# A change to a kernel

A Trainium2 kernel in raw Bass. Each change is traced through the code before it is run; then its result is given, and at the end why.

## The inputs

From the reference program:

~~~python
kernel_name = 'mk_flamingo_gated_d2_seqx_r4_4bfe82'
~~~

The reference program's inputs, by name, type and shape:

~~~text
x: float32 [4, 1024, 256]
ctx_1024: float32 [4, 77, 256]
mask_BxS2_bf0: bool [4, 77]
g_xattn: float32 [2]
g_ffn: float32 [2]
L0_xattn_Wq_c: float32 [256, 256]
L0_xattn_bq_c: float32 [256]
L0_xattn_Wk_s: float32 [256, 256]
L0_xattn_bk_s: float32 [256]
L0_xattn_Wv_s: float32 [256, 256]
L0_xattn_bv_s: float32 [256]
L0_xattn_Wq_s: float32 [256, 256]
L0_xattn_bq_s: float32 [256]
L0_xattn_Wk_c: float32 [256, 256]
L0_xattn_bk_c: float32 [256]
L0_xattn_Wv_c: float32 [256, 256]
L0_xattn_bv_c: float32 [256]
L0_xattn_Wg: float32 [256, 512]
L0_xattn_bg: float32 [256]
L0_ffn_Wr: float32 [256, 8]
L0_ffn_Wi: float32 [8, 256, 256]
L0_ffn_Wo: float32 [8, 256, 256]
L1_xattn_W: float32 [256, 256]
L1_xattn_b: float32 [256]
L1_ffn_w1_w: float32 [1024, 256]
L1_ffn_w1_s: float32 [1024]
L1_ffn_w2_w: float32 [1024, 256]
L1_ffn_w2_s: float32 [1024]
L1_ffn_h1_w: float32 [1024, 1024]
L1_ffn_h1_s: float32 [1024]
L1_ffn_h2_w: float32 [1024, 1024]
L1_ffn_h2_s: float32 [1024]
L1_ffn_w3_w: float32 [256, 1024]
L1_ffn_w3_s: float32 [256]
~~~

## The kernel

This version passes the check below. Parts that the changes do not touch are left out, as marked.

~~~python
from contextlib import ExitStack
import numpy as np
import concourse.bass as bass
from concourse import mybir
F32 = mybir.dt.float32
F32R = mybir.dt.float32r
BF16 = mybir.dt.bfloat16
I32 = mybir.dt.int32
U8 = mybir.dt.uint8
U16 = mybir.dt.uint16
ALU = mybir.AluOpType
ACT = mybir.ActivationFunctionType
X = mybir.AxisListType.X
P = 128
B, S, D, L = 4, 1024, 256, 77
KC = D // P
JT = S // P
NT = B * JT
G = 4
NG = NT // G
GN = G * P
E = 8
HID = 1024
HC = HID // P
BL = B * L
NW = (2 * KC + 2 * HC) * HID + HC * D
SLICE = 2048
REST_SLICES = (NW - HC * HID) // SLICE
NCHECK = NW // SLICE
EPS = 1e-5
FAR = -3.0e38
TAKEN = 3.0e38
SCALE = float(D) ** -0.5
LP = 96
COLS = ["bk_s", "bq_s", "bv_s", "bv_c", "bq_c", "bk_c", "b1"]
ROWS = ["bv_s", "bg", "bv_c"]
REST = ["w1", "w2", "w3", "h1"]
AW = ["Wk_sT", "Wq_sT", "Wv_sT", "W1T", "Wq_c", "Wk_c", "Wv_cT", "WgT0", "WgT1"]
EXPERTS_AFTER = {0: (0, 1), 1: (2, 3), 2: (4, 5), 3: (6,), 4: (7,)}
TILE_BEFORE = (0, 2, 4, 5, 6, 7, 8, 9)
XUPD_A = NT
STATS_A = 2 * B + B
UP_A = NT
def program(nc, d):
    ctx = ExitStack()
    with ctx:
        base = -(-nc.sbuf_base // 32) * 32
        room = {"x": (0, 32768), "small": (32768, 40960), "weights": (40960, 131072),
                "work": (131072, 212800)}
        cursor = {k: v[0] for k, v in room.items()}
        bytes_of = {U8: 1, U16: 2, BF16: 2}
        def place(region, name, shape, dt=F32, at=None):
            size = int(np.prod(shape[1:])) * bytes_of.get(dt, 4)
            size = -(-size // 32) * 32
            start = cursor[region] if at is None else at
            assert start + size <= room[region][1], (name, start + size)
            cursor[region] = start + size
            return nc.alloc_sbuf_tensor_at(name, shape, dt, offset=base + start)
        def sem(name):
            return ctx.enter_context(nc.semaphore(name))
        x = place("x", "x_residual", [P, NT, D])
        ident = place("small", "identity", [P, P])
        stat = place("small", "ln_stats", [P, JT, 6])
        agg = place("small", "ln_aggregate", [P, JT, 2])
        mv = place("small", "ln_mean_var", [P, NT, 2])
        veps = place("small", "ln_var_eps", [P, NT])
        rstd = place("small", "ln_rstd", [P, NT])
        eps_t = place("small", "eps", [P, JT])
        half_t = place("small", "minus_half", [P, JT])
        graw = place("small", "gates_raw", [P, 4])
        gt = place("small", "gates_tanh", [P, 4])
        gh = place("small", "gate_half", [P, 1])
        cols = place("small", "bias_columns", [P, len(COLS), KC])
        sc1 = place("small", "mlp_scales", [P, 4, HC])
        sc3 = place("small", "mlp_out_scale", [P, D])
        nmc = place("small", "neg_max_c", [P, G])
# ... lines 77 to 88 left out
        KT = place("weights", "keys_T", [P, KC, BL])
        QT = place("weights", "queries_T", [P, KC, BL])
        VV = place("weights", "values_and_gate", [LP, B, 2 * D])
        IT = place("weights", "interpolation_T", [LP, S])
# ... lines 93 to 106 left out
        SS = place("weights", "sub2char_and_gate", [LP, B, 2 * D])
# ... lines 108 to 118 left out
        for into, t in ((mlp_f, h2_raw), (mlp_r, h2_round)):
            into["h2"] = t[:].rearrange("p (k c) -> p k c", k=HC)
        assert n_h2 * 4 <= wi_at - h2_at and n_rest % SLICE == 0 and n_h2 % SLICE == 0
        wk = room["work"][0]
        rows = place("work", "bias_rows", [1, len(ROWS), D])
# ... lines 124 to 131 left out
        VT = place("work", "values_T", [P, KC, BL])
# ... lines 133 to 166 left out
        EC = place("work", "probs_c", [P, G, L], at=aw_at)
        PT = place("work", "probs_c_T", [LP, GN])
# ... lines 169 to 179 left out
        xd = place("work", "x_norm_d", [P, G, D], at=ha_at - G * D * 4)
        assert dead_at + G * D * 4 <= ha_at and dead_at <= ha_at - G * D * 4
        hb_f = place("work", "hidden_b", [P, HC, GN], at=hb_at)
        ha_h = place("work", "hidden_a_high", [P, HC, GN], F32R)
# ... lines 184 to 191 left out
        ps = ctx.enter_context(nc.psum_tensor("psum", [P, 8, 512], F32))
# ... lines 193 to 249 left out
        fin = sem("both_ways_in_psum")
        th_r = sem("gate_tanh_ready")
        dif_r = sem("both_ways_subtracted")
# ... lines 253 to 292 left out
        lo_r = sem("hidden_low_ready")
        d4_ps = sem("mlp_output_in_psum")
        def col(name, m):
            return cols[:, COLS.index(name), m:m + 1]
        def row(name):
            return rows[:, ROWS.index(name), :]
        def wa(name):
            return aw[:, AW.index(name)]
        def of(t, i, *rest):
            return t[:, bass.ds(i, 1)].rearrange("p o c -> p (o c)")
        class Steps:
            def __init__(self, eng, s):
                self.eng, self.s, self.start, self.n = eng, s, 0, 0
            def mark(self, ins):
                ins.then_inc(self.s, 1)
                self.n += 1
            def wait(self, back=0):
                self.eng.wait_ge(self.s, self.start + self.n - back)
            def link(self, ins):
                self.mark(ins)
                self.wait()
            def enter(self, i, per):
                self.first = self.start + self.n
                self.start, self.n, self.per = self.first + i * per, 0, per
            def leave(self, passes):
                assert self.n == self.per, (self.n, self.per)
                self.start, self.n = self.first + passes * self.per, 0
        def weave(c, tile, step):
            k = 0
            for i, f in enumerate(step):
                if i in TILE_BEFORE:
                    tile(c - 1, k)
                    k += 1
                f(c)
            assert k == JT
        def sum_banks(b, j):
            return (j % 2, 2 + j % 2) if not isinstance(b, int) else (2, 3)
        def d_bank(c, first):
            return (4 if first else 2) + 2 * (c % 2)
        def pair_of(i):
            return 2 * (i // E) + i % 2, i % E // 2
        block = ctx.enter_context(nc.Block())
        @block.sync
        def _(sp):
            sp.dma_start(ctxT[:], d["ctxT"]).then_inc(ctx_in, 16)
            for t, n in ((cols, "cols"), (ident, "ident"), (rows, "rows"), (ctxr, "ctx"),
                         (maskT, "maskT"), (wr, "Wr"), (sc1, "scales")):
                sp.dma_start(t[:], d[n]).then_inc(small_in, 16)
            sp.dma_start(graw[:], d["gates"].partition_broadcast(P)).then_inc(small_in, 16)
            sp.dma_start(sc3[:], d["w3_s"].partition_broadcast(P)).then_inc(small_in, 16)
            sp.wait_ge(aw1_in, 16)
            for b in range(B):
                if b == 1:
                    sp.dma_start(wi[:], d["Wi"]).then_inc(exp_in, 16)
                    sp.dma_start(wo[:], d["Wo"]).then_inc(exp_in, 16)
                sp.dma_start(x[:, b * JT:(b + 1) * JT, :], d["x"][b].rearrange("(p j) c -> p j c", p=P)
                             ).then_inc(x_in[b], 16)
            sp.wait_ge(fin, NT)
            sp.wait_ge(th_r, NT)
            sp.wait_ge(xupd, NT)
            for i, examined in enumerate((0, 1, 4, 7)):
                if i:
                    sp.wait_ge(ck_r, examined)
                rows_k = SLICE // HID
                sp.dma_start(h2_part[:].rearrange("p (k c) -> p k c", k=rows_k),
                             d["h2"][:, i * rows_k:(i + 1) * rows_k, :]).then_inc(part_in, 16)
                if i == 0:
                    for n in REST:
                        sp.dma_start(mlp_f[n], d[n]).then_inc(rest_in, 16)
            sp.wait_ge(y_ps, 4 * NT)
            sp.dma_start(mlp_f["h2"], d["h2"]).then_inc(h2_in, 16)
            with sp.Fori(0, NG) as n:
                sp.wait_ge(xupd, XUPD_A + G + n * G)
                src = x[:, bass.ds(n * G, G), :]
# ... lines 367 to 369 left out
        N_SMALL = 9 * 16
        N_FIRST = 4
        @block.tensor
        def _(pe):
            mm = pe.matmul
            def transposes(src, slot, done):
                for k in range(KC):
                    last = pe.transpose(ps[:, slot, k * P:(k + 1) * P], src[:, k * P:(k + 1) * P], ident[:])
                last.then_inc(done, 1)
# ... lines 379 to 417 left out
            def expert(e):
                if e == 0:
                    pe.wait_ge(exp_in, 32)
                    pe.wait_ge(map_v, 6)
                if e >= 4:
                    pe.wait_ge(ex_l, e - 3)
                for m in range(KC):
                    for k in range(KC):
                        last = mm(ps[:, e % 4, m * D:(m + 1) * D], wi[:, k, e, m * P:(m + 1) * P], wo[:, k, e, :],
                                  start=(k == 0), stop=(k == KC - 1))
                last.then_inc(ex_ps, 1)
            def a_turn(c, q):
                for j in range(q * G, (q + 1) * G):
                    pe.wait_ge(xn_r, c * JT + (j + 1))
                    if j >= 2:
                        pe.wait_ge(xT_r, c * JT + (j - 1))
                    transposes(xn[:, j, :], 4 + j % 2, tp)
            def a_back_scores(c):
                pe.wait_ge(xT_r, (c + 1) * JT)
                pe.wait_ge(map_b, 2 * c + 2)
                for h in range(2):
                    for k in range(KC):
                        last = mm(ps[0:L, 6 + h, :], A2b[:, k, :], xnT[:, k, h * 512:(h + 1) * 512],
                                  start=(k == 0), stop=(k == KC - 1))
                last.then_inc(s2_ps, 1)
            def a_scores_T(c):
                for h in range(2):
                    for k in range(KC):
                        last = mm(ps[0:L, 4 + h, :], A1b[:, k, :], xnT[:, k, h * 512:(h + 1) * 512],
                                  start=(k == 0), stop=(k == KC - 1))
                    last.then_inc(s1_ps, 1)
            def a_scores(c):
                pe.wait_ge(s1_s, 2 * c + 2)
                for j in range(JT):
                    last = pe.transpose(ps[:, 4 + j // G, (j % G) * L:(j % G + 1) * L],
                                        s1s[:, j * P:(j + 1) * P], ident[0:L, 0:L])
                    if j % G == G - 1:
                        last.then_inc(s1b_ps, 1)
            def a_probs_back_T(c):
                pe.wait_ge(p2_r, 2 * c + 2)
                for j in range(JT):
                    last = pe.transpose(ps[:, 6 + j // G, (j % G) * L:(j % G + 1) * L],
                                        P2[:, j * P:(j + 1) * P], ident[0:L, 0:L])
                    if j % G == G - 1:
                        last.then_inc(p2t_ps, 1)
            def a_pool(c):
                pe.wait_ge(p2t_v, 2 * c + 2)
                for j in range(JT):
                    last = mm(ps[0:L, 6, 0:D], P2T[:, j, :], xn[:, j, :], start=(j == 0), stop=(j == JT - 1))
                last.then_inc(r2_ps, 1)
            def a_pooled_T(c):
                pe.wait_ge(r2_v, c + 1)
                for k in range(KC):
                    last = pe.transpose(ps[:, 7, k * L:(k + 1) * L], r2n[:, k * P:(k + 1) * P], ident[0:L, 0:L])
                last.then_inc(t2_ps, 1)
            def a_sub2char(c):
                pe.wait_ge(t2_v, c + 1)
                for m in range(KC):
                    for k in range(KC):
                        last = mm(ps[:, 7, m * L:(m + 1) * L], wa("Wv_cT")[:, k, m * P:(m + 1) * P], t2T[:, k, :],
                                  start=(k == 0), stop=(k == KC - 1))
                last.then_inc(st_ps, 1)
                for k in range(KC):
                    mm(ps[0:L, 6, 0:D], t2T[:, k, :], wa("Wv_cT")[:, k, :], start=(k == 0), stop=False)
                mm(ps[0:L, 6, 0:D], ones[0:1, 0:L], row("bv_c"), start=False, stop=True).then_inc(so_ps, 1)
            def a_probs_T(c):
                for q in range(2):
                    pe.wait_ge(e1n, c * JT + (q + 1) * G)
                    for j in range(G):
                        last = pe.transpose(ps[0:L, 4 + q, j * P:(j + 1) * P], E1[:, q * G + j, :], ident[:])
                    last.then_inc(p1t_ps, 1)
            def a_sub2char_gate(c):
                pe.wait_ge(st_v, 2 * c + 2)
                for m in range(KC):
                    last = mm(ps[0:L, 7, 0:D], sT[:, m, :], wa("WgT1")[:, m, :], start=(m == 0), stop=(m == KC - 1))
                last.then_inc(sg_ps, 1)
            def a_sum(b, j):
                if j == 0:
                    pe.wait_ge(p1t_v, 2 * b + 2)
                    pe.wait_ge(so_v, b + 1)
                    pe.wait_ge(sg_v, b + 1)
                if isinstance(b, int):
                    pe.wait_ge(dif_r, b * JT + j)
                elif j >= 2:
                    pe.wait_ge(dif_r, b * JT + (j - 1))
                t = slice(j * P, (j + 1) * P)
                first, second = sum_banks(b, j)
                mm(ps[:, first, :], P1T[:, t], of(VV, b), start=True, stop=False)
                mm(ps[:, first, D:2 * D], IT[:, t], SS[:, bass.ds(b, 1), D:2 * D].rearrange("p o c -> p (o c)"),
                   start=False, stop=True)
                mm(ps[:, second, 0:D], IT[:, t], SS[:, bass.ds(b, 1), 0:D].rearrange("p o c -> p (o c)"),
                   start=True, stop=True).then_inc(fin, 1)
            steps = [lambda c: a_turn(c, 0), lambda c: a_turn(c, 1), a_back_scores, a_scores_T, a_scores,
                     a_probs_back_T, a_pool, a_pooled_T, a_sub2char, a_probs_T, a_sub2char_gate]
            pe.wait_ge(map_v, 6)
            for k, f in enumerate(steps):
                f(0)
                for e in EXPERTS_AFTER.get(k, ()):
                    expert(e)
            pe.wait_ge(ex_l, E)
            pe.wait_ge(it_in, 16)
            pe.wait_ge(zero_ready, 4)
            with pe.Fori(1, B) as c:
                weave(c, a_sum, steps)
                pe.wait_ge(dif_r, c * JT)
            def b_turn(g, s, tiles, before):
                if before is not None:
                    pe.wait_ge(xupc, 1 + G * before)
                for j in tiles:
                    pe.wait_ge(xn_r, NT + 1 + j + G * g)
                    pe.wait_ge(xT_r, NT - 1 + j + G * g)
                    transposes(xn[:, s * G + j, :], j % 2, tp)
            def b_route_T(g, s):
                pe.wait_ge(xT_r, NT + G + G * g)
                n = 0
                for k in range(KC):
                    for a, c in ((xTh, wrh), (xTl, wrh), (xTh, wrl)):
                        last = mm(ps[0:E, 0, :], c[:, k, :], a[:, s, k, :], start=(n == 0), stop=(n == 3 * KC - 1))
                        n += 1
                last.then_inc(rt_ps, 1)
            def b_route(g):
                if not isinstance(g, int):
                    pe.compute_val(g + 1)
                pe.wait_ge(const_ready, 4)
                pe.wait_ge(rt_s, g + 1)
                for j in range(G):
                    last = pe.transpose(ps[:, 1, j * E:(j + 1) * E], lgT[:, j * P:(j + 1) * P], ident[0:E, 0:E])
                last.then_inc(rb_ps, 1)
            def b_experts(g, s, i):
                j, pair = pair_of(i)
                pe.wait_ge(y_free, 1 + i + 4 * G * g)
                n = 0
                for k in range(KC):
                    for a, c in ((xTh, wexp_h), (xTh, wexp_l), (xTl, wexp_h)):
                        last = mm(ps[:, 4 + i % 4, :], a[:, s, k, j * P:(j + 1) * P],
                                  c[:, k, pair * 2 * D:(pair + 1) * 2 * D],
                                  start=(n == 0), stop=(n == 3 * KC - 1))
                        n += 1
                last.then_inc(y_ps, 1)
            def c_turn(c, before):
                if before is not None:
                    pe.wait_ge(xupc, 1 + G * before)
                for j in range(G):
                    pe.wait_ge(xnc_r, 1 + j + G * c)
                    if j >= 2:
                        pe.wait_ge(xTc_r, G * c + (j - 1))
                    transposes(xnc[:, j, :], 2 + j % 2, tpc)
            def c_project(c):
                pe.wait_ge(xTc_r, G * c + G)
                for m in range(KC):
                    for k in range(KC):
                        last = mm(ps[:, 2 + m, :], wa("W1T")[:, k, m * P:(m + 1) * P], xcT[:, k, :],
                                  start=(k == 0), stop=(k == KC - 1))
                    last.then_inc(xp_ps, 1)
            def c_scores_T(c, b):
                pe.wait_ge(yb_r, b + 1)
                pe.wait_ge(xp_r, 2 * c + 2)
                for k in range(KC):
                    last = mm(ps[0:L, 2, :], yTb[:, k, :], xpT[:, k, :], start=(k == 0), stop=(k == KC - 1))
                last.then_inc(sc_ps, 1)
            def c_scores(c):
                pe.wait_ge(sc_s, c + 1)
                for j in range(G):
                    last = pe.transpose(ps[:, 3, j * L:(j + 1) * L], scT[:, j * P:(j + 1) * P], ident[0:L, 0:L])
                last.then_inc(sb_ps, 1)
            def c_probs_T(c):
                pe.wait_ge(ec_r, G * c + G)
                for j in range(G):
                    last = pe.transpose(ps[0:L, 2, j * P:(j + 1) * P], EC[:, j, :], ident[:])
                last.then_inc(pt_ps, 1)
            def c_attend(c, b, routed):
                pe.wait_ge(pt_r, c + 1)
                if routed is not None:
                    pe.wait_ge(lg_r, routed + 1)
                for j in range(G):
                    mm(ps[:, j, 0:D + 1], PT[:, j * P:(j + 1) * P], of(yk, b), start=True, stop=True
                       ).then_inc(o_ps, 1)
            def bc_pass(g, s, c, b, before, ahead):
                steps = {}
                if ahead:
# ... lines 598 to 600 left out
                    steps[9] = [lambda: b_route(g + 1)]
                if c is not None:
                    steps[5] = [lambda: c_turn(c, None if ahead else before)]
                    steps[7] = [lambda: c_project(c)]
                    steps[8] = [lambda: c_scores_T(c, b)]
                    steps.setdefault(9, []).append(lambda: c_scores(c))
                    steps[11] = [lambda: c_probs_T(c)]
                    steps[13] = [lambda: c_attend(c, b, g + 1 if ahead else None)]
                for i in range(G * E // 2):
                    b_experts(g, s, i)
                    if c is None and i % 2 == 0:
                        a_sum(B - 1, i // 2)
                    for step in steps.get(i, ()):
                        step()
# ... lines 615 to 618 left out
            pe.wait_ge(dif_r, NT)
            with pe.Fori(0, NG // 2 - 1) as i:
                bc_pass(2 * i + 1, 1, 2 * i, i, 2 * i, True)
                bc_pass(2 * i + 2, 0, 2 * i + 1, i, 2 * i + 1, True)
# ... lines 623 to 627 left out
            def stage_d(short):
                if short:
                    w = mlp_r
                    xT, ha, hb = (xdT_h, xdT_l), (ha_h, ha_l), (hb_h, hb_l)
                else:
                    w = mlp_f
                    xT, ha, hb = (xdT_f,), (ha_f,), (hb_f,)
                def product(o, stationary, moving, last_k, n_k, k):
                    parts = [(a, b) for a in stationary for b in moving]
                    for i, (a, b) in enumerate(parts):
                        last = mm(o, a, b, start=(k == 0 and i == 0), stop=(k == n_k - 1 and i == len(parts) - 1))
                    return last
                def turn(n):
                    for j in range(G):
                        pe.wait_ge(xn_r, 2 * NT + 1 + j + G * n)
                        pe.wait_ge(xT_r, 2 * NT - 1 + j + G * n)
                        transposes(xd[:, j, :], j % 2, tp)
                def hidden_ready(n, layer, k):
                    if short:
                        pe.wait_ge(lo_r, 3 * HC * n + HC * layer + k + 1)
                    elif layer == 0:
                        pe.wait_ge(h_r, HC * n + k + 1)
                    else:
                        pe.wait_ge(g_r, 2 * HC * n + HC * (layer - 1) + k + 1)
                def group(n, ahead, first=False):
# ... lines 653 to 657 left out
                    for c in range(HC):
                        a = d_bank(c, first)
                        if c >= 2:
                            pe.wait_ge(h_r, HC * n + c - 1)
                        elif not first:
                            pe.wait_ge(up_r, UP_A + G * n - 2 + 2 * c)
                        for name, bank in (("w1", a), ("w2", a + 1)):
# ... lines 665 to 667 left out
                        last.then_inc(d1_ps, 1)
                        if first and c in chain:
                            chain[c]()
                    if first:
                        pe.wait_ge(h_r, HC)
                        pe.wait_ge(xupc, 1 + NT)
                    for layer, (name, src) in enumerate((("h1", ha), ("h2", hb))):
                        if short and layer:
                            pe.wait_ge(h2_rd, n_h2 // SLICE)
                        for c in range(HC):
# ... lines 678 to 686 left out
                    for j in range(G):
                        if j == 2 and ahead:
                            turn(n + 1)
                        for k in range(HC):
# ... lines 691 to 696 left out
                group(0, True, first=True)
                with pe.Fori(1, NG - 1) as n:
                    group(n, True)
                group(NG - 1, False)
            pe.wait_ge(fl_r, 1)
            long = pe.value_load(flag[:].bitcast(I32))
            with pe.If(long == 0):
                stage_d(True)
            with pe.Else():
                pe.wait_ge(again_in, 16 * (len(REST) + 1))
                stage_d(False)
        @block.scalar
        def _(act):
# ... lines 710 to 718 left out
            def expert(e):
                act.wait_ge(ex_ps, e + 1)
                act.activation(wexp_h[:, :, e * D:(e + 1) * D],
                               ps[:, e % 4, :].rearrange("p (m c) -> p m c", m=KC), ACT.Copy).then_inc(ex_h, 1)
            def a_turn(c, q):
                for j in range(q * G, (q + 1) * G):
                    act.wait_ge(tp, c * JT + (j + 1))
                    act.activation(xnT[:, :, j * P:(j + 1) * P],
                                   ps[:, 4 + j % 2, 0:D].rearrange("p (k c) -> p k c", k=KC), ACT.Copy
                                   ).then_inc(xT_r, 1)
            def a_scores_T(c):
                for h in range(2):
                    act.wait_ge(s1_ps, 2 * c + h + 1)
                    act.activation(s1s[:, h * 512:(h + 1) * 512], ps[0:L, 4 + h, :], ACT.Identity,
                                   bias=c1b[:, 0:1]).then_inc(s1_s, 1)
            def a_exp_back(c):
                act.wait_ge(s2_b, c + 1)
                for h in range(2):
                    act.activation(P2[:, h * 512:(h + 1) * 512], ps[0:L, 6 + h, :], ACT.Exp, bias=mx2[:, 2:3],
                                   scale=1.0, accum_out=rs2[:, h:h + 1]).then_inc(p2_r, 1)
            def a_exp(c):
                for j in range(JT):
                    if j % G == 0:
                        act.wait_ge(nm_r, 2 * c + (j // G + 1))
                    act.activation(E1[:, j, :], ps[:, 4 + j // G, (j % G) * L:(j % G + 1) * L], ACT.Exp,
                                   bias=nm1[:, j:j + 1], scale=1.0, accum_out=rs1[:, j:j + 1]).then_inc(e1_r, 1)
            def a_probs_T(c):
                for q in range(2):
                    act.wait_ge(p1t_ps, 2 * c + (q + 1))
                    act.activation(P1T[0:L, q * GN:(q + 1) * GN], ps[0:L, 4 + q, :], ACT.Copy).then_inc(p1t_v, 1)
            def a_sum(b, j):
                q = j % 2
                act.wait_ge(fin, b * JT + (j + 1))
                if j >= 2:
                    act.wait_ge(up_r, b * JT + (j - 1))
                first, second = sum_banks(b, j)
                act.activation(ssb[:, q, :], ps[:, second, 0:D], ACT.Copy).then_inc(ss_r, 1)
                act.activation(th[:, q, :], ps[:, first, D:2 * D], ACT.Tanh, scale=0.5).then_inc(th_r, 1)
            def nothing(c):
                pass
            steps = [lambda c: a_turn(c, 0), lambda c: a_turn(c, 1), nothing, a_scores_T, a_exp_back,
                     a_exp, nothing, nothing, nothing, a_probs_T, nothing]
            for k, f in enumerate(steps):
# ... lines 762 to 764 left out
                for e in EXPERTS_AFTER.get(k, ()):
                    expert(e)
            with act.Fori(1, B) as c:
                weave(c, a_sum, steps)
            def examine(raw, column, before):
                low = raw.bitcast(U16).rearrange("p (n h) -> p n h", h=2)[:, :, 0:1]
                act.activation(dump[:], low.rearrange("p n o -> p (n o)"), ACT.Copy,
                               accum_out=lowsum[:, bass.ds(column, 1)]).then_inc(ck_r, 1)
                act.wait_ge(ck_r, before + 1)
            def rest_slice(i, before):
                part = slice(i * SLICE, (i + 1) * SLICE) if isinstance(i, int) else bass.ds(i * SLICE, SLICE)
                examine(rest_raw[:, part], i, before)
                act.activation(rest_round[:, part], rest_raw[:, part], ACT.Copy).then_inc(rd_r, 1)
            def h2_slice(i, before):
                act.wait_ge(part_in, 16 * i + 16)
                examine(h2_part[:], REST_SLICES + i, before)
            def b_high(g, s, tiles):
                for j in tiles:
                    act.wait_ge(tp, NT + 1 + j + G * g)
                    act.activation(xTh[:, s, :, j * P:(j + 1) * P],
                                   ps[:, j % 2, 0:D].rearrange("p (k c) -> p k c", k=KC), ACT.Copy
                                   ).then_inc(xh_r, 1)
            def b_logits(g):
                act.wait_ge(rt_ps, g + 1)
                act.activation(lgT[:], ps[0:E, 0, :], ACT.Copy).then_inc(rt_s, 1)
            def b_exp(g):
                act.wait_ge(lg_r, g + 1)
                act.activation(pex[:], lsub[:], ACT.Exp).then_inc(ee_r, 1)
            def c_turn(c):
                for j in range(G):
                    act.wait_ge(tpc, 1 + j + G * c)
                    act.activation(xcT[:, :, j * P:(j + 1) * P],
                                   ps[:, 2 + j % 2, 0:D].rearrange("p (k c) -> p k c", k=KC), ACT.Copy).then_inc(xTc_r, 1)
            def c_project(c):
                for m in range(KC):
                    act.wait_ge(xp_ps, 2 * c + m + 1)
                    act.activation(xpT[:, m, :], ps[:, 2 + m, :], ACT.Relu, bias=col("b1", m)).then_inc(xp_r, 1)
            def c_scores_T(c, b):
                act.wait_ge(sc_ps, c + 1)
                act.wait_ge(yb_r, b + 1)
                act.activation(scT[:], ps[0:L, 2, :], ACT.Identity, bias=mcolb[:, 0:1]).then_inc(sc_s, 1)
            def c_exp(c):
                act.wait_ge(mc_r, c + 1)
                for j in range(G):
                    act.activation(EC[:, j, :], ps[:, 3, j * L:(j + 1) * L], ACT.Exp, bias=nmc[:, j:j + 1],
                                   scale=1.0).then_inc(ec_r, 1)
            def c_probs_T(c):
                act.wait_ge(pt_ps, c + 1)
                act.activation(PT[0:L, :], ps[0:L, 2, :], ACT.Copy).then_inc(pt_r, 1)
            def bc_pass(g, s, c, b):
                if g is not None:
                    b_high(g, s, range(G))
                if c is not None:
                    c_turn(c)
                if g is not None:
                    b_logits(g)
                if c is not None:
                    c_project(c)
                    c_scores_T(c, b)
                    c_exp(c)
                    c_probs_T(c)
                if g is not None:
                    b_exp(g)
            bc_pass(0, 0, None, None)
            a_sum(B - 1, 0)
            b_high(1, 1, (0, 1))
            a_sum(B - 1, 1)
            b_high(1, 1, (2, 3))
            a_sum(B - 1, 2)
            b_logits(1)
            for j in (3, 4, 5):
                a_sum(B - 1, j)
            b_exp(1)
            a_sum(B - 1, 6)
            a_sum(B - 1, 7)
            act.wait_ge(zero_ready, 5)
            with act.Fori(0, NG // 2 - 1) as i:
                bc_pass(2 * i + 2, 0, 2 * i, i)
                h2_slice(i, 3 * i)
# ... lines 844 to 854 left out
            def stage_d(short):
                def turn(n):
                    for j in range(G):
                        act.wait_ge(tp, 2 * NT + 1 + j + G * n)
                        dst, done = (xdT_h, xh_r) if short else (xdT_f, xT_r)
                        act.activation(dst[:, :, j * P:(j + 1) * P],
                                       ps[:, j % 2, 0:D].rearrange("p (k c) -> p k c", k=KC), ACT.Copy
                                       ).then_inc(done, 1)
                def high(c, full, part, ready, count):
                    if short:
                        act.wait_ge(ready, count)
                        act.activation(part[:, c, :], full[:, c, :], ACT.Copy).then_inc(hi_r, 1)
                def group(n, ahead, first=False):
                    chain = {0: lambda: c_scores_T(NG - 1, B - 1), 2: lambda: c_exp(NG - 1),
                             4: lambda: c_probs_T(NG - 1)}
                    for c in range(HC):
                        act.wait_ge(d1_ps, HC * n + c + 1)
                        act.activation(ha_f[:, c, :], ps[:, d_bank(c, first), :], ACT.Silu,
                                       scale=sc1[:, 0, c:c + 1]).then_inc(sil_r, 1)
                        if first and c in chain:
                            chain[c]()
                        if c >= 1:
# ... lines 877 to 888 left out
                group(0, True, first=True)
                with act.Fori(1, NG - 1) as n:
                    group(n, True)
                group(NG - 1, False)
            act.wait_ge(fl_r, 1)
            long = act.value_load(flag[:].bitcast(I32))
            with act.If(long == 0):
                stage_d(True)
            with act.Else():
                act.wait_ge(rd_r, REST_SLICES)
                act.wait_ge(h2_rd, n_h2 // SLICE)
# ... lines 900 to 903 left out
        def _(dve):
            st = Steps(dve, dstep)
            def wait_alone(s, value):
                if not isinstance(value, int):
                    dve.compute_val(value)
                dve.wait_ge(const_ready, 3)
                dve.wait_ge(s, value)
            def steps_alone():
                wait_alone(st.s, st.start + st.n)
            def measure(tile, k):
                st.mark(dve.bn_stats(stat[:, k, :], of(x, tile)))
            def aggregate(t0, n, k, done):
                steps_alone()
                for j in range(n):
                    st.mark(dve.bn_aggr(agg[:, k + j, :], stat[:, k + j, :]))
                steps_alone()
                dve.tensor_copy(mv[:, bass.ds(t0, n), :], agg[:, k:k + n, :]).then_inc(done, 1)
            def normalise(tile, dst, done=xn_r):
                dve.tensor_scalar(dst, of(x, tile), mv[:, bass.ds(tile, 1), 0:1].rearrange("p o c -> p (o c)"),
                                  rstd[:, bass.ds(tile, 1)], ALU.subtract, ALU.mult).then_inc(done, 1)
# ... lines 924 to 946 left out
            def batch_stats(b):
                dve.wait_ge(x_in[b], 16)
                for j in range(JT):
                    measure(b * JT + j, j)
                aggregate(b * JT, JT, 0, stats)
# ... lines 952 to 964 left out
            def expert(e):
                dve.wait_ge(ex_h, e + 1)
                dve.tensor_tensor(wexp_l[:, :, e * D:(e + 1) * D], ps[:, e % 4, :].rearrange("p (m c) -> p m c", m=KC),
                                  wexp_h[:, :, e * D:(e + 1) * D].bitcast(F32), ALU.subtract).then_inc(ex_l, 1)
            dve.wait_ge(map_v, 6)
            def a_start(c):
                st.mark(dve.tensor_copy(c1b[:], c1[:, bass.ds(c, 1)]))
                st.wait()
                dve.tensor_copy(A1b[:], A1[:, :, bass.ds(c * L, L)]).then_inc(map_b, 1)
                dve.tensor_copy(A2b[:], A2[:, :, bass.ds(c * L, L)]).then_inc(map_b, 1)
                for j in range(JT):
                    normalise(c * JT + j, xn[:, j, :])
            def a_max_back(c):
                dve.wait_ge(s2_ps, c + 1)
                st.link(dve.tensor_reduce(mx2[:, 0:1], ps[0:L, 6:8, :], mybir.AxisListType.XY, ALU.max))
                st.link(dve.tensor_scalar(mx2[:, 1:2], mx2[:, 0:1], c2[:, bass.ds(c, 1)], None, ALU.add))
                dve.tensor_tensor(mx2[:, 2:3], c2[:, bass.ds(c, 1)], mx2[:, 1:2], ALU.subtract).then_inc(s2_b, 1)
            def a_max(c):
                for q in range(2):
                    dve.wait_ge(s1b_ps, 2 * c + (q + 1))
                    dve.tensor_reduce(nm1[:, q * G:(q + 1) * G],
                                      ps[:, 4 + q, 0:G * L].rearrange("p (j c) -> p j c", j=G), X, ALU.max,
                                      negate=True).then_inc(nm_r, 1)
            def a_probs_back_T(c):
                for q in range(2):
                    dve.wait_ge(p2t_ps, 2 * c + (q + 1))
                    dve.tensor_copy(P2T[:, q * G:(q + 1) * G, :],
                                    ps[:, 6 + q, 0:G * L].rearrange("p (j c) -> p j c", j=G)).then_inc(p2t_v, 1)
                st.link(dve.tensor_tensor(rs2[:, 2:3], rs2[:, 0:1], rs2[:, 1:2], ALU.add))
                st.link(dve.reciprocal(rs2[:, 3:4], rs2[:, 2:3]))
            def a_pool(c):
                for q in range(2):
                    dve.wait_ge(e1_r, c * JT + (q + 1) * G)
                    st.link(dve.reciprocal(ri1[:, q * G:(q + 1) * G], rs1[:, q * G:(q + 1) * G]))
                    for j in range(q * G, (q + 1) * G):
                        dve.tensor_scalar(E1[:, j, :], E1[:, j, :], ri1[:, j:j + 1], None, ALU.mult).then_inc(e1n, 1)
                dve.wait_ge(r2_ps, c + 1)
                dve.tensor_scalar(r2n[:], ps[0:L, 6, 0:D], rs2[:, 3:4], None, ALU.mult).then_inc(r2_v, 1)
            def a_pooled_T(c):
                dve.wait_ge(t2_ps, c + 1)
                dve.tensor_copy(t2T[:], ps[:, 7, 0:KC * L].rearrange("p (k c) -> p k c", k=KC)).then_inc(t2_v, 1)
            def a_sub2char(c):
                dve.wait_ge(st_ps, c + 1)
                for m in range(KC):
                    dve.tensor_scalar(sT[:, m, :], ps[:, 7, m * L:(m + 1) * L], col("bv_c", m), None, ALU.add
                                      ).then_inc(st_v, 1)
                dve.wait_ge(so_ps, c + 1)
                dve.tensor_scalar(SS[0:L, bass.ds(c, 1), 0:D].rearrange("p o c -> p (o c)"), ps[0:L, 6, 0:D],
                                  gh[0:L, 0:1], None, ALU.mult).then_inc(so_v, 1)
            def a_sub2char_gate(c):
                dve.wait_ge(sg_ps, c + 1)
                dve.tensor_copy(SS[0:L, bass.ds(c, 1), D:2 * D].rearrange("p o c -> p (o c)"), ps[0:L, 7, 0:D]
                                ).then_inc(sg_v, 1)
            def a_sum(b, j):
                q = j % 2
                dve.wait_ge(th_r, b * JT + (j + 1))
                if j >= 2:
                    wait_alone(xupd, b * JT + (j - 1))
                dve.tensor_tensor(u1[:, q, :], ps[:, sum_banks(b, j)[0], 0:D], ssb[:, q, :], ALU.subtract
                                  ).then_inc(dif_r, 1)
                dve.wait_ge(dif_r, b * JT + (j + 1))
                st.link(dve.scalar_tensor_tensor(u1[:, q, :], th[:, q, :], 1.0, u1[:, q, :], ALU.add, ALU.mult))
                dve.scalar_tensor_tensor(u1[:, q, :], ssb[:, q, :], 2.0, u1[:, q, :], ALU.mult, ALU.add
                                         ).then_inc(up_r, 1)
                if j >= 2:
                    measure(b * JT + (j - 2), G + (j - 2) % G)
                if j == G + 1:
                    aggregate(b * JT, G, G, stats)
            def a_sum_end(b):
                for i in range(JT - 2, JT):
                    wait_alone(xupd, b * JT + (i + 1))
                    measure(b * JT + i, G + i % G)
                aggregate(b * JT + G, G, G, stats)
            def nothing(c):
                pass
            steps = [nothing, nothing, a_max_back, nothing, a_max, a_probs_back_T, a_pool, a_pooled_T,
                     a_sub2char, nothing, a_sub2char_gate]
            dve.wait_ge(inv, 1)
            a_start(0)
            for k, f in enumerate(steps):
                if k == 8:
                    dve.wait_ge(zero_ready, 4)
                f(0)
                for e in EXPERTS_AFTER.get(k, ()):
                    expert(e)
                if k in (0, 1, 3):
                    batch_stats({0: 1, 1: 2, 3: 3}[k])
            dve.wait_ge(inv, B)
            with dve.Fori(1, B) as c:
                st.enter(c - 1, A_STEPS)
                a_start(c)
                weave(c, a_sum, steps)
                a_sum_end(c - 1)
            st.leave(B - 1)
            def b_norm(g, s, tiles):
                dve.wait_ge(tp, NT - G + G * g)
                for j in tiles:
                    normalise(G * g + j, xn[:, s * G + j, :])
            b_norm(0, 0, range(G))
            st.link(dve.tensor_copy(wrh[:], wr[:]))
            st.link(dve.tensor_tensor(wrl[:], wr[:], wrh[:].bitcast(F32), ALU.subtract))
            dve.memset(lg[:, 0:2, :], FAR).then_inc(y_free, 1)
            dve.memset(lg[:, 2:4, :], FAR).then_inc(y_free, 1)
            dve.memset(want[:, 0:2, :], FAR).then_inc(y_free, 1)
            dve.memset(want[:, 2:4, :], FAR).then_inc(y_free, 1)
            dve.wait_ge(y_free, 4)
            def b_low(g, s, tiles):
                for j in tiles:
                    dve.wait_ge(xh_r, G * g + j + 1)
                    t = slice(j * P, (j + 1) * P)
                    dve.tensor_tensor(xTl[:, s, :, t], ps[:, j % 2, 0:D].rearrange("p (k c) -> p k c", k=KC),
                                      xTh[:, s, :, t].bitcast(F32), ALU.subtract).then_inc(xT_r, 1)
            def b_route(g, s):
                dve.wait_ge(rb_ps, g + 1)
                st.mark(dve.tensor_copy(lg[:, :, 0:E], ps[:, 1, 0:G * E].rearrange("p (j e) -> p j e", j=G)))
                steps_alone()
                for j in range(G):
                    st.mark(dve.max(top[:, j, :], lg[:, j, 0:E]))
                st.wait()
                dve.tensor_tensor(lsub[:], lg[:, :, 0:E], top[:, :, 0:1].broadcast_to([P, G, E]), ALU.subtract
                                  ).then_inc(lg_r, 1)
                st.mark(dve.tensor_copy(want[:, :, 0:2], top[:, :, 0:2]))
                steps_alone()
                for j in range(G):
                    st.mark(dve.match_replace(marked[:, j, :], want[:, j, :], lg[:, j, :], TAKEN))
                dve.wait_ge(ee_r, g + 1)
                st.link(dve.tensor_reduce(sme[:], pex[:], X, ALU.add))
                st.mark(dve.scalar_tensor_tensor(pm[:], marked[:, :, 0:E], TAKEN, pex[:], ALU.is_ge, ALU.mult))
                st.link(dve.reciprocal(rie[:], sme[:]))
                st.link(dve.tensor_scalar(rig[:], rie[:], gt[:, 2:3], None, ALU.mult))
                st.link(dve.tensor_tensor(coef[:, s], pm[:], rig[:].unsqueeze(2).broadcast_to([P, G, E]), ALU.mult))
            def b_add(g, s, m):
                for h in range(2):
                    for i in (2 * m, 2 * m + 1):
                        j, pair = pair_of(i)
                        e = 2 * pair + h
                        if h == 0:
                            dve.wait_ge(y_ps, 4 * G * g + i + 1)
                            dve.wait_ge(y_free, 4 * G * g + i + 3)
                        else:
                            st.wait(back=1 - i % 2)
                        ins = dve.scalar_tensor_tensor(of(x, G * g + j), ps[:, 4 + i % 4, h * D:(h + 1) * D],
                                                       coef[:, s, j, e:e + 1], of(x, G * g + j), ALU.mult, ALU.add)
                        if h == 0:
                            st.mark(ins)
                        else:
                            ins.then_inc(y_free, 1)
            def b_measure(g, half):
                wait_alone(y_free, 4 * G * g + 4 + (half + 1) * E)
                for j in (2 * half, 2 * half + 1):
                    measure(G * g + j, j)
            def b_end(g):
                b_measure(g, 1)
                aggregate(G * g, G, 0, stats)
            def c_batch(b):
                st.link(dve.tensor_copy(mcolb[:], mcol[:, bass.ds(b, 1)]))
                dve.tensor_copy(yTb[:], ypT[:, :, bass.ds(b * L, L)]).then_inc(yb_r, 1)
            def c_norm(c):
                dve.wait_ge(inv, INV_A + 1 + c)
                for j in range(G):
                    normalise(G * c + j, xnc[:, j, :], xnc_r)
            def c_max(c):
                dve.wait_ge(sb_ps, c + 1)
                dve.tensor_reduce(nmc[:], ps[:, 3, 0:G * L].rearrange("p (j c) -> p j c", j=G), X, ALU.max,
                                  negate=True).then_inc(mc_r, 1)
            def c_update(c):
                dve.wait_ge(o_ps, G * c + G)
                st.link(dve.reciprocal(ric[:], ps[:, 0:G, D:D + 1].rearrange("p j o -> p (j o)")))
                for j in range(G):
                    t = G * c + j
                    dve.scalar_tensor_tensor(of(x, t), ps[:, j, 0:D], ric[:, j:j + 1], of(x, t),
                                             ALU.mult, ALU.add).then_inc(xupc, 1)
            def c_stats(c):
                for j in range(G):
                    wait_alone(xupc, 2 + G * c + j)
                    measure(G * c + j, G + j)
                aggregate(G * c, G, G, stats_c)
            def bc_pass(g, s, c, b, ahead, c_before):
                steps = {m: [] for m in range(G * E // 4)}
                if ahead:
# ... lines 1145 to 1147 left out
                    steps[5].append(lambda: b_route(g + 1, 1 - s))
                if c is not None:
                    b_end(c)
                if ahead:
                    b_norm(g + 1, 1 - s, (2, 3))
                if c is not None:
                    steps[1].append(lambda: c_norm(c))
                    if b is not None:
                        steps[1].append(lambda: c_batch(b))
                    steps[4].append(lambda: c_max(c))
                    steps[6].append(lambda: c_update(c))
                steps[3].append(lambda: b_measure(g, 0))
                if c_before is not None:
                    steps[3].append(lambda: c_stats(c_before))
                for m in range(G * E // 4):
                    if c is None:
                        a_sum(B - 1, m)
                    b_add(g, s, m)
                    for step in steps[m]:
# ... lines 1167 to 1171 left out
            bc_pass(0, 0, None, None, True, None)
            a_sum_end(B - 1)
            dve.wait_ge(inv, INV_A)
            bc_pass(1, 1, 0, 0, True, None)
            bc_pass(2, 0, 1, None, True, 0)
            with dve.Fori(1, NG // 2 - 1) as i:
                st.enter(i - 1, BC_STEPS)
                bc_pass(2 * i + 1, 1, 2 * i, i, True, 2 * i - 1)
                bc_pass(2 * i + 2, 0, 2 * i + 1, None, True, 2 * i)
            st.leave(NG // 2 - 2)
            bc_pass(NG - 1, 1, NG - 2, B - 1, False, NG - 3)
            b_end(NG - 1)
# ... lines 1184 to 1187 left out
            def stage_d(short):
                def norm(n):
                    for j in range(G):
                        normalise(G * n + j, xd[:, j, :])
                def low_turn(n):
                    if short:
                        for j in range(G):
                            dve.wait_ge(xh_r, NT + G * n + j + 1)
                            t = slice(j * P, (j + 1) * P)
                            dve.tensor_tensor(xdT_l[:, :, t], ps[:, j % 2, 0:D].rearrange("p (k c) -> p k c", k=KC),
                                              xdT_h[:, :, t].bitcast(F32), ALU.subtract).then_inc(xT_r, 1)
                def low(c, full, part, rest, n_high):
                    if short:
                        dve.wait_ge(hi_r, n_high)
                        dve.tensor_tensor(rest[:, c, :], full[:, c, :], part[:, c, :].bitcast(F32), ALU.subtract
                                          ).then_inc(lo_r, 1)
                def update(n, j):
                    dve.wait_ge(d4_ps, G * n + j + 1)
                    dve.wait_ge(xupd, XUPD_A - 1 + j + G * n)
                    dve.tensor_tensor(ud[:, j % 2, :], ps[:, 2 + j, 0:D], sc3[:], ALU.mult).then_inc(up_r, 1)
                def group(n, ahead, first=False):
                    chain = {1: lambda: c_max(NG - 1), 5: lambda: c_update(NG - 1)}
                    for c in range(HC):
# ... lines 1211 to 1213 left out
                        if c:
                            low(c - 1, ha_f, ha_h, ha_l, 3 * HC * n + c)
                        if first and c in chain:
                            chain[c]()
                    low(HC - 1, ha_f, ha_h, ha_l, 3 * HC * n + HC)
# ... lines 1219 to 1235 left out
                group(0, True, first=True)
                with dve.Fori(1, NG - 1) as n:
                    group(n, True)
                group(NG - 1, False)
# ... lines 1240 to 1243 left out
            long = dve.value_load(flag[:].bitcast(I32))
            with dve.If(long == 0):
                stage_d(True)
            st.n = steps_before
            with dve.Else():
                stage_d(False)
        @block.gpsimd
        def _(pool):
            st = Steps(pool, pstep)
            def invert(t0, n, n_stats, ready=stats, done=inv):
                pool.wait_ge(ready, n_stats)
                v = mv[:, bass.ds(t0, n), 1:2].rearrange("p t o -> p (t o)")
                st.link(pool.tensor_tensor(veps[:, bass.ds(t0, n)], v, eps_t[:, 0:n], ALU.add))
                pool.tensor_tensor(rstd[:, bass.ds(t0, n)], veps[:, bass.ds(t0, n)], half_t[:, 0:n], ALU.pow
                                   ).then_inc(done, 1)
# ... lines 1259 to 1266 left out
            pool.wait_ge(zero_ready, 4)
            with pool.Fori(0, B) as b:
                st.enter(b, 2)
                for j in range(JT):
                    pool.wait_ge(up_r, b * JT + (j + 1))
# ... lines 1272 to 1275 left out
                invert(b * JT + G, G, 2 * b + B + 2)
            st.leave(B)
            invert(0, G, STATS_A + 1)
            invert(G, G, STATS_A + 2)
            with pool.Fori(2, NG) as g:
                st.enter(g - 2, 2)
                invert(G * (g - 2), G, g - 1, stats_c, inv_c)
                invert(G * g, G, STATS_A + 1 + g)
            st.leave(NG - 2)
            invert(NT - 2 * G, G, NG - 1, stats_c, inv_c)
            pool.wait_ge(h2_in, 16)
# ... lines 1287 to 1289 left out
            invert(NT - G, G, NG, stats_c, inv_c)
            with pool.Fori(0, NG) as n:
                for j in range(G):
                    pool.wait_ge(up_r, UP_A + 1 + G * n + j)
                    xt = of(x, G * n + j)
                    pool.tensor_tensor(xt, xt, ud[:, j % 2, :], ALU.add).then_inc(xupd, 1)
INV_A = B + 2 * B
A_STEPS = 1 + 2 + 2 + 2 + JT + JT + JT
BC_STEPS = 2 * (1 + G + 1 + G + 5 + G * E // 2 + 2 * G + 1 + 2 * G) + 1
def interpolation():
    pos = (np.arange(S, dtype=np.float32) + np.float32(0.5)) * np.float32(L / S) - np.float32(0.5)
    pos = np.clip(pos, np.float32(0), np.float32(L - 1))
    lo = np.floor(pos).astype(np.int32)
    hi = np.minimum(lo + 1, L - 1)
    w = (pos - lo.astype(np.float32)).astype(np.float32)
    m = np.zeros((LP, S), np.float32)
    np.add.at(m, (lo, np.arange(S)), 1 - w)
    np.add.at(m, (hi, np.arange(S)), w)
    return np.ascontiguousarray(m.reshape(LP, P, JT).transpose(0, 2, 1).reshape(LP, S))
def kernel(**inputs):
    import concourse.bacc as bacc
    from concourse.bass_utils import run_bass_kernel_spmd as run
    a = {k: np.asarray(v) for k, v in inputs.items()}
    def chunks(w):
        return np.ascontiguousarray(w.reshape(-1, P, w.shape[-1]).transpose(1, 0, 2))
    def column(v):
        return np.ascontiguousarray(v.reshape(-1, P).T)
    pre = "L0_xattn_"
    wg = a[pre + "Wg"]
# ... lines 1319 to 1345 left out
    d = {n: nc.dram_tensor("in_" + n, v.shape, mybir.dt.from_np(v.dtype), kind="ExternalInput").ap()
         for n, v in arrays.items()}
    d["out"] = nc.dram_tensor("out", (NG, P, G, D), F32, kind="ExternalOutput").ap()
# ... lines 1349 to 1353 left out
~~~

## The check

Each version is built for the chip and then run in the instruction-level simulator with its race detector on. The run must end, and the outputs must be finite and agree with the reference within bounds. A version can fail by a data race, a semaphore race, a deadlock, NaN or inf, wrong values, a read of memory that it has not written, or a refusal by the build. The simulator fills memory that was never written with NaN and refuses most reads of bytes that still belong to an earlier tile. The race detector takes semaphore waits and drains, with what follows from them, as order. Queue order serves between TensorE's matmuls and transposes, except in the row-tile case below; on another engine it does not order a compute instruction's write after an earlier compute instruction's read, whatever the distance. It also counts as data races, when nothing orders them, two engines on one PSUM bank and 32-partition quadrant, reads included; two matmuls from different row tiles of one tiling mode into one bank and quadrant; and two Pool instructions in which different Q7 cores both read or both write the same 16 partitions, the cores being counted from each operand's start partition. A wait on an engine's compute instruction covers its earlier compute instructions. Most reads of SBUF or PSUM bytes last written under another tensor's name are refused, padding included.

## Change 1, to the kernel above

~~~diff
--- before.py
+++ after.py
@@ -37,7 +37,7 @@
 REST = ["w1", "w2", "w3", "h1"]
 AW = ["Wk_sT", "Wq_sT", "Wv_sT", "W1T", "Wq_c", "Wk_c", "Wv_cT", "WgT0", "WgT1"]
 EXPERTS_AFTER = {0: (0, 1), 1: (2, 3), 2: (4, 5), 3: (6,), 4: (7,)}
-TILE_BEFORE = (0, 2, 4, 5, 6, 7, 8, 9)
+TILE_BEFORE = (0, 1, 4, 5, 6, 7, 8, 9)
 XUPD_A = NT
 STATS_A = 2 * B + B
 UP_A = NT
@@ -326,7 +326,7 @@
                 f(c)
             assert k == JT
         def sum_banks(b, j):
-            return (j % 2, 2 + j % 2) if not isinstance(b, int) else (2, 3)
+            return (2, 3) if isinstance(b, int) and b == B - 1 else (j % 2, 2 + j % 2)
         def d_bank(c, first):
             return (4 if first else 2) + 2 * (c % 2)
         def pair_of(i):
@@ -496,7 +496,7 @@
                     pe.wait_ge(p1t_v, 2 * b + 2)
                     pe.wait_ge(so_v, b + 1)
                     pe.wait_ge(sg_v, b + 1)
-                if isinstance(b, int):
+                if isinstance(b, int) and b == B - 1:
                     pe.wait_ge(dif_r, b * JT + j)
                 elif j >= 2:
                     pe.wait_ge(dif_r, b * JT + (j - 1))
@@ -1050,17 +1050,20 @@
                 if k in (0, 1, 3):
                     batch_stats({0: 1, 1: 2, 3: 3}[k])
             dve.wait_ge(inv, B)
-            with dve.Fori(1, B) as c:
-                st.enter(c - 1, A_STEPS)
+            a_start(1)
+            weave(1, a_sum, steps)
+            with dve.Fori(2, B) as c:
+                st.enter(c - 2, A_STEPS)
                 a_start(c)
+                a_sum_end(c - 2)
                 weave(c, a_sum, steps)
-                a_sum_end(c - 1)
-            st.leave(B - 1)
+            st.leave(B - 2)
             def b_norm(g, s, tiles):
                 dve.wait_ge(tp, NT - G + G * g)
                 for j in tiles:
                     normalise(G * g + j, xn[:, s * G + j, :])
             b_norm(0, 0, range(G))
+            a_sum_end(B - 2)
             st.link(dve.tensor_copy(wrh[:], wr[:]))
             st.link(dve.tensor_tensor(wrl[:], wr[:], wrh[:].bitcast(F32), ALU.subtract))
             dve.memset(lg[:, 0:2, :], FAR).then_inc(y_free, 1)
~~~

### Trace

1. Hunks in order.
- `TILE_BEFORE` becomes (0, 1, 4, ...): on PE, ACT and DVE, tile 1 of batch c-1 goes before step 1 instead of step 2.
- `sum_banks`: banks (2, 3) now only for an integer b equal to B-1; otherwise (j%2, 2+j%2).
- PE `a_sum`: the strict `dif_r` wait is limited to the same case.
- DVE: pass c=1 is peeled with integers, the loop becomes `Fori(2, B)`, and `a_sum_end` of the previous batch moves after the next `a_start`. `st.enter(c - 2)` and `st.leave(B - 2)` follow. `a_sum_end(B - 2)` moves after `b_norm(0, 0, range(G))`. Touched: `stat`, `agg`, `mv`, `u1`, `xn`, and semaphores `dstep`, `stats`, `xupd`.

2. Does `weave` still place eight tiles? The tuple has eight distinct indices, all below the 11 steps of each engine, so `assert k == JT` holds. All three engines use the same tuple.

3. Do banks agree between engines? In the peeled DVE pass, b = c-1 = 0 is an integer. The old function would have given (2, 3), while PE and ACT hold a register and use (0, 2) and (1, 3). The new test sends b=0 to (j%2, 2+j%2), so tile 0 is banks 0 and 2, tile 1 is 1 and 3 on all engines. For b=3 in the mixed phase all get (2, 3). PE's wait takes the same condition, and PE calls `a_sum` with an integer only for B-1. Agreement holds.

4. Does tile 1 moved earlier make a cycle? PE order in pass c: sum 0, turn 0 (j=0..3), sum 1, turn 1. Sum 1 has j<2, so it waits on neither `dif_r` value. Turn 1 at j=4 waits `xT_r` c*8+3, which ACT gives in its own turn 0. At j=5 it waits c*8+4, which ACT gives after its `a_sum(b, 1)`; that needs `fin` b*8+2, already issued by PE. ACT's `up_r` wait is only for j>=2. DVE has `nothing` at steps 0 and 1, so its order does not alter: sum 0, sum 1, max back. No cycle.

5. Can ACT overwrite `ssb[:, 1]` or `th[:, 1]` early? The last reader is DVE's tile 7 of the previous batch, whose final operation increments `up_r`. ACT at j=1 waits on `fin` only. PE's sum 1 follows turn 0, which waited `xn_r` c*8+1 from `a_start(c)`, and that normalise follows the tile 7 operations on DVE. A wait on it covers earlier DVE instructions, and ACT itself waited `tp` in its turn 0. Had tile 1 gone before step 0 this path would be absent; before step 1 it is present. For slot 0, PE's end-of-pass `pe.wait_ge(dif_r, c * JT)` waits for tile 7's difference, which follows tile 6's `up_r` operation. Both slots close.

6. PSUM for the earlier tile 1: it writes banks 1 and 3. The turns use banks 4 and 5. Prior readers of banks 1 and 3 are tile 7's ACT copy, tanh and DVE difference. DVE waited `th_r` before the difference, so PE's `dif_r` wait covers all three. On the first pass the experts' readers are covered by `pe.wait_ge(ex_l, E)`.

7. Batch indices of the moved end. Peeled pass: sums of batch 0. c=2: `a_start(2)`, `a_sum_end(0)`, sums of batch 1. c=3: `a_start(3)`, `a_sum_end(1)`, sums of batch 2. Afterwards `a_sum_end(2)`. Each batch 0..2 ends once, in order.

8. Step counts. Per trip: a_start 1, a_sum_end 2 measures + 4 aggregates, max back 2, probs back 2, pool 2, sums 8 links + 6 measures + 4 aggregates = 31. `A_STEPS` = 7 + 24 = 31. The peeled pass counts by integers into `st.n`; `enter` then sets first from that sum and adds (c-2)*31. `leave(2)` adds 62. Correct.

9. `u1` reuse: batch b's tiles 0 and 1 write `u1` with no wait in `a_sum`, while Pool may still read tiles 6 and 7 of batch b-1. At c=2, `a_sum_end(0)` waits `xupd` 7 and 8 before `weave(2)`. At c=3 it waits 15 and 16. For batch 3, `a_sum_end(2)` waits 23 and 24 before `bc_pass(0, ...)`. Every reuse is closed.

10. `stat` and `agg`: sums 6 and 7 measure tiles 4 and 5 into slots 4 and 5; the end measures 6 and 7 into slots 6 and 7, and aggregates 4..7. The intervening `a_start` writes no slot. The next measure at j=2 comes after the end's `bn_aggr`, waited by `steps_alone`. The end's last `tensor_copy` reads `agg`; the next write of it comes at j=5, after several `st.link` waits that cover the copy. Inside the end, the writes to slots 6, 7 follow the j=5 `bn_aggr` similarly.

11. Does anything before the moved end need it? Pool waits `stats` 2b+B+2 before leaving batch b: 6, 8, 10. `a_start(c)` waits only `dstep`. It reads `mv`, `rstd`, `x` of batch c, ready since `dve.wait_ge(inv, B)`, while Pool and the end write batch c-2: disjoint. Pool must take 6 before batch 1's updates; the end for batch 0 precedes batch 1's first `up_r`. No cycle.

12. `a_start(c)` overwriting `xn`, `c1b`, `A1b`, `A2b`: the DVE's earlier waits on `r2_ps`, `s1b_ps` and `s2_ps` in pass c-1 cover PE's reads, and `s1b_ps` follows `s1_s` of ACT, which read `c1b`. These waits are in the weave, not in the end.

13. `b_norm(0)` now precedes `a_sum_end(2)`. It reads tiles 0..3 of x, `mv`, `rstd`. The mid-batch Pool invert is in left-out lines 1272 to 1275, but Pool's printed `invert(b * JT + G, ...)` closes each trip, and DVE in `weave(3)` waits `xupd` 17 and above, which covers all Pool work of batches 0 and 1. Its `xn` targets were last read by PE before `r2_ps`, already waited. Its `tp` wait of 28 needs only PE's turns. The later `inv` waits see the same total.

14. Neighbours: the peeled `a_start(1)` follows the `inv` wait; integer arguments to `bass.ds` are already used by `f(0)`. The integer path of `wait_alone` skips `compute_val` legally. `wrh` now follows the end, with no shared bytes. The left-out parts of bc_pass are unchanged; nothing is inferred from them.

15. Forecast: no fault stands. The riskiest access is ACT's write of `ssb[:, 1]` for tile 1, moved ahead of step 1; it closes through `pe.wait_ge(xn_r, c * JT + (j + 1))` in turn 0. The second, `u1` reuse, closes through `wait_alone(xupd, b * JT + (i + 1))`. The version is expected to pass.

Verdict before the run: it passes the check (chance of passing: 90 in 100).

### Result

The version passed the check.

## Why change 1 passed

A near version failed with a data race:

~~~text
PsumBankConflict: PSUM bank conflict (core 0): PE WRITE(psum) and the earlier DVE READ(psum) both use PSUM bank 2, partitions 0-31, and nothing orders them: the earlier instruction is DVE instruction #166 and engine PE is only synchronized with DVE instructions through #163.
Prior Instruction I-5254 : DVE TensorTensor wait:S[gate_tanh_ready]>=2 out=[dt.float32@update_91_set+256:[[512, 128], [1, 256]]] in=[dt.float32@psum_set+1024:[[4096, 128], [1, 256]], dt.float32@sub2char_of_tile_90_set+256:[[512, 128], [1, 256]]] op=AluOpType.subtract  update:S[both_ways_subtracted]++1
[cut]
~~~

From that version to this one:

~~~diff
--- before.py
+++ after.py
@@ -327,5 +327,5 @@
             assert k == JT
         def sum_banks(b, j):
-            return (j % 2, 2 + j % 2) if not isinstance(b, int) else (2, 3)
+            return (2, 3) if isinstance(b, int) and b == B - 1 else (j % 2, 2 + j % 2)
         def d_bank(c, first):
             return (4 if first else 2) + 2 * (c % 2)
@@ -497,5 +497,5 @@
                     pe.wait_ge(so_v, b + 1)
                     pe.wait_ge(sg_v, b + 1)
-                if isinstance(b, int):
+                if isinstance(b, int) and b == B - 1:
                     pe.wait_ge(dif_r, b * JT + j)
                 elif j >= 2:
~~~

The place where it could most easily have broken is the peeled `weave(1, a_sum, steps)` on DVE. There b is the integer 0, while PE and ACT still run that pass with a register. `return (2, 3) if isinstance(b, int) and b == B - 1 else (j % 2, 2 + j % 2)` gives all three engines the same pair: tile 0 in banks 0 and 2, tile 1 in banks 1 and 3.

The near version returned (2, 3) for any integer. Its message shows the result: the DVE subtract waiting `gate_tanh_ready` >= 2 is tile 1, and its psum offset of 1024 floats is bank 2, although PE had put that tile's first sum in bank 1. The PE instruction is not named. It is likely tile 2's second product, which goes to bank 2 after `pe.wait_ge(dif_r, b * JT + (j - 1))`, here a wait for 1 that covers only tile 0's difference. Tile 1's read of bank 2 was therefore unordered.

In the passing version that DVE read is in bank 1. Bank 2 held tile 0's second product, whose ACT reader is covered by that same wait through `th_r`. The deciding rule is the message's, and the PSUM skill page agrees: two engines must not use one bank and quadrant unordered. That the near version also subtracts from the wrong tile's data follows from the code.

On a chip. No chip run of this version is shown, and a pass in the simulator leaves that open.

The trace in hindsight. Step 3 decided it: it names the integer b = 0 on DVE against the register on PE and ACT, and the bank pair all three now get. Step 4 is false in "At j=5 it waits c*8+4, which ACT gives after its `a_sum(b, 1)`". ACT's turn 0 covers j = 0 to 3 and so reaches c*8+4 itself, before `a_sum(b, 1)`; the first value from turn 1 is c*8+5, which PE needs at j=6. The absence of a cycle stands. Steps 9, 11 and 13 lean on Pool's update and mid-batch invert, which are partly left out. The pass settles their doubts for the checker. The count of 31 in step 8 recounts correctly.

To carry over. When one engine's loop pass is peeled from a register index to a Python integer, check every helper that branches on `isinstance(b, int)`, and compare the PSUM banks it returns with those of the engines that still loop.
